# A change to a kernel

A Trainium2 kernel in raw Bass. Each change is traced through the code before it is run; then its result is given, and at the end why.

## The inputs

The reference program's inputs, by name, type and shape:

~~~text
x: float32 [8, 2048, 64]
adj: float32 [8, 2048, 2048]
nodemask: float32 [8, 2048]
L0_gnn_U: float32 [2048, 16]
L0_gnn_w_scale: float32 []
L1_gnn_W0: float32 [64, 128]
L1_gnn_b0: float32 [128]
L1_gnn_W1: float32 [128, 128]
L1_gnn_b1: float32 [128]
L1_gnn_W2: float32 [128, 128]
L1_gnn_b2: float32 [128]
L1_gnn_Wout: float32 [128, 64]
L1_gnn_bout: float32 [64]
L2_gnn_W_neighbors: float32 [64, 64]
L2_gnn_W_self: float32 [64, 64]
L2_gnn_bias: float32 [1, 64]
L3_gnn_kernel: float32 [64, 64]
~~~

## The kernel

This version passes the check below. Parts that the changes do not touch are left out, as marked.

~~~python
from contextlib import ExitStack
import numpy as np
import concourse.bass as bass
from concourse import mybir
def adjacency_stack_kernel(
    nc: bass.Bass,
    x: bass.AP,
    adj: bass.AP,
    nodemask: bass.AP,
    U: bass.AP,
    w_scale: bass.AP,
    W0: bass.AP,
    b0: bass.AP,
    W1: bass.AP,
    b1: bass.AP,
    W2: bass.AP,
    b2: bass.AP,
    Wout: bass.AP,
    bout: bass.AP,
    W_neighbors: bass.AP,
    W_self: bass.AP,
    bias: bass.AP,
    W_l3: bass.AP,
    out: bass.AP,
):
    fp32 = mybir.dt.float32
    bf16 = mybir.dt.bfloat16
    ALU = mybir.AluOpType
    ACT = mybir.ActivationFunctionType
    X = mybir.AxisListType.X
    B, N, C = x.shape
    HID = W1.shape[0]
    R = U.shape[1]
    P = 128
    T = N // P
    G = 4
    NG = T // G
    GN = G * P
    SLOTS = 4
    T_LOADS = T // SLOTS
    K_LOADS = (T - SLOTS) // SLOTS
    LOADS = T_LOADS + K_LOADS
    DMA = 16
    POOL_COLS = [704] + [1216] * (T - 1)
    DEG_EPS = 1e-12
    LN_EPS = 1e-5
    HALF = N // 2
    assert P == 2 * C and HID == P and T == 16 and NG == 4
    with ExitStack() as ctx:
        def sb(name, shape, dt=fp32):
            return ctx.enter_context(nc.sbuf_tensor(name, shape, dt))
        def sem(name):
            return ctx.enter_context(nc.semaphore(name))
        adjT = sb("adjT", [P, T, N])
        rows = sb("rows", [P, SLOTS, N])
        work = sb("work", [P, 3, N])
        ustat = sb("ustat", [P, N], bf16)
        umov = sb("umov", [P, N], bf16)
        xa = sb("xa", [P, T, C])
        xb = sb("xb", [P, T, C])
        w0s = sb("w0s", [P, HID])
        w1 = sb("w1", [P, HID])
        w2 = sb("w2", [P, HID])
# ... lines 64 to 69 left out
        b1b = sb("b1b", [P, HID])
        b2b = sb("b2b", [P, HID])
        boutb = sb("boutb", [P, C])
        biasb = sb("biasb", [P, C])
        wsc = sb("wsc", [P, 1])
        mask = sb("mask", [P, B, T])
# ... lines 76 to 78 left out
        colsum = sb("colsum", [P, T])
# ... lines 80 to 87 left out
        moments = sb("moments", [P, G, 2])
        var = sb("var", [P, G])
        rstd = sb("rstd", [P, G])
        xs = sb("xs", [P, 2, C])
        hT = work[:, 0, :]
        ys = work[:, 0, T * C:2 * T * C].rearrange("p (t c) -> p t c", c=C)
        msg = work[:, 1, :].rearrange("p (t d) -> p t d", d=HID)
        xT = work[:, 1, 0:T * C].rearrange("p (u n) -> p u n", n=P)
        agg = work[:, 2, 0:2 * GN].rearrange("p (s n) -> p s n", n=GN)
        yv = [work[:, 2, 1024 + i * 256:1280 + i * 256].rearrange("p (t c) -> p t c", c=C) for i in range(2)]
        x1m = xb
        x2b = work[:, 0, 0:T * C].rearrange("p (t c) -> p t c", c=C)
        diag = xb[:, :, :].rearrange("p (s t) c -> p s (t c)", s=2)
        adjT_flat = adjT[:, :, :].rearrange("p j i -> p (j i)")
        u_nat = adjT[:, 0, 0:T * R].rearrange("p (t r) -> p t r", r=R)
        u_rest = adjT[:, 1, 0:T * R].rearrange("p (t r) -> p t r", r=R)
        ustat_nat = adjT[:, 2, 0:HALF].bitcast(bf16).rearrange("p (t s r) -> p t s r", s=8, r=R)
        umov_nat = adjT[:, 3, 0:HALF].bitcast(bf16).rearrange("p (t s r) -> p t s r", s=8, r=R)
        ident_b = adjT[:, 4, 0:P // 2].bitcast(bf16)
        ps = ctx.enter_context(nc.psum_tensor("ps", [P, 8, 512], fp32))
# ... lines 108 to 119 left out
        half_summed = sem("half_summed")
        logits_done = sem("logits_done")
        sigmoid_done = sem("sigmoid_done")
        pool_added = sem("pool_added")
        dve_added = sem("dve_added")
# ... lines 125 to 129 left out
        acc_done = sem("acc_done")
        agg_ready = sem("agg_ready")
        hidden_done = sem("hidden_done")
        h_ready = sem("h_ready")
        diag_ready = sem("diag_ready")
        msg_done = sem("msg_done")
        msg_ready = sem("msg_ready")
        post_done = sem("post_done")
        post_read = sem("post_read")
        xT_done = sem("xT_done")
        xT_ready = sem("xT_ready")
        rowsum_ready = sem("rowsum_ready")
        dinv_ready = sem("dinv_ready")
        dinv_set = sem("dinv_set")
        bout_masked = sem("bout_masked")
        x1m_ready = sem("x1m_ready")
# ... lines 146 to 150 left out
        x_ready = sem("x_ready")
# ... lines 152 to 154 left out
        X_L0, X_L1, X_L2, X_L3, X_ALL = 0, NG, 2 * NG, 3 * NG, 4 * NG
        ACC_A, ACC_B, ACC_C, ACC_L2, ACC_L3, ACC_ALL = [i * NG for i in range(6)]
        AGG_L1, AGG_L2, AGG_L3, AGG_ALL = 2, 2 + NG, 2 + 2 * NG, 2 + 3 * NG
        all_rows = adj.rearrange("b n m -> (b n) m")
        def rows_of(b, J):
            at = b * N + J * P
            return all_rows[at:at + P, :] if isinstance(b, int) else all_rows[bass.ds(at, P), :]
        def nodes_of(a, b):
            v = a[b, :, :] if isinstance(b, int) else a[bass.ds(b, 1), :, :].rearrange("a n c -> (a n) c")
            return v.rearrange("(t p) c -> p t c", p=P)
        def T_loaded(b, I):
            return DMA * (b * LOADS + (I // SLOTS + 1))
        def K_loaded(b, J):
            if J >= T - SLOTS:
                return T_loaded(b, J)
            return DMA * (b * LOADS + (T_LOADS + (T - SLOTS - 1 - J) // SLOTS + 1))
        block = ctx.enter_context(nc.Block())
        @block.sync
        def _(sp):
            sp.dma_start(u_nat, U.rearrange("(t p) r -> p t r", p=P)).then_inc(u_loaded, DMA)
            def load_T(b, I):
                if I >= SLOTS:
                    sp.wait_ge(row_flipped, b * 2 * T + 2 * (I - SLOTS + 1))
                    sp.wait_ge(row_summed, b * 2 * T + 2 * (I - SLOTS + 1))
                sp.dma_start(rows[:, I % SLOTS, :], rows_of(b, I)).then_inc(row_loaded[I % SLOTS], DMA)
            def load_K(b, J, src):
                sp.wait_ge(pool_added, b * T + (T - SLOTS - J))
                sp.wait_ge(dve_added, b * T + (T - SLOTS - J))
                sp.wait_ge(half_summed, b * T + (T - SLOTS - J))
                sp.dma_start(rows[:, J % SLOTS, :], src).then_inc(row_loaded[J % SLOTS], DMA)
            def store(b, g):
                sp.wait_ge(x_ready, b * X_ALL + (X_L3 + g + 1))
                sp.dma_start(nodes_of(out, b)[:, g * G:(g + 1) * G, :],
                             xb[:, g * G:(g + 1) * G, :]).then_inc(stored, DMA)
# ... lines 189 to 196 left out
            for dst, src in ((w1, W1), (w2, W2), (wout, Wout)):
                sp.dma_start(dst[:, :], src).then_inc(const_loaded, DMA)
            for dst, src in ((b0b, b0), (b1b, b1), (b2b, b2), (boutb, bout)):
                sp.dma_start(dst[:, :], src.partition_broadcast(P)).then_inc(const_loaded, DMA)
            sp.dma_start(biasb[:, :], bias[0, :].partition_broadcast(P)).then_inc(const_loaded, DMA)
            sp.dma_start(wsc[:, :], w_scale.partition_broadcast(P)).then_inc(const_loaded, DMA)
            sp.dma_start(mask[:, :, :], nodemask).then_inc(const_loaded, DMA)
            for g in range(NG):
                sp.dma_start(xa[:, g * G:(g + 1) * G, :],
                             nodes_of(x, 0)[:, g * G:(g + 1) * G, :]).then_inc(x_loaded, DMA)
            for I in range(SLOTS, T):
                load_T(0, I)
            def batch(b, last, after=B):
                for J in range(T - SLOTS - 1, -1, -1):
                    at = after * N - (N - J * P)
                    load_K(b, J, all_rows[at:at + P, :] if last else all_rows[bass.ds(at, P), :])
                if not last:
                    sp.wait_ge(pool_added, b * T + T)
                    sp.wait_ge(dve_added, b * T + T)
                    sp.wait_ge(half_summed, b * T + T)
                    for I in (1, 2, 3, 0):
                        load_T(b + 1, I)
                    sp.wait_ge(x_ready, b * X_ALL + X_L3)
                    for g in (1, 2, 3, 0):
                        sp.dma_start(xa[:, g * G:(g + 1) * G, :],
                                     nodes_of(x, b + 1)[:, g * G:(g + 1) * G, :]).then_inc(x_loaded, DMA)
                for g in range(NG - 1):
                    if not last:
                        for I in range((g + 1) * G, (g + 2) * G):
                            load_T(b + 1, I)
                    store(b, g)
                store(b, NG - 1)
                sp.wait_ge(stored, (b + 1) * NG * DMA)
                sp.sem_inc(stores_over, 1)
            with sp.Fori(1, B) as after:
# ... lines 232 to 234 left out
        def _(pe):
# ... lines 236 to 245 left out
            def flip_row(b, I):
                pe.wait_ge(row_loaded[I % SLOTS], T_loaded(b, I))
                for h in range(2):
                    if I >= 1:
                        pe.wait_ge(adjT_ready, b * 2 * T + (2 * (I - 1) + h + 1))
                    for j in range(T // 2):
                        last = pe.transpose(ps[:, 4 + 2 * h + j // G, (j % G) * P:(j % G + 1) * P],
                                            rows[:, I % SLOTS, (h * T // 2 + j) * P:(h * T // 2 + j + 1) * P],
                                            ident[:, :])
                    last.then_inc(row_flipped, 1)
            def narrow(bank, g, feats, k):
                for o in range(2):
                    last = pe.matmul(ps[o * C:(o + 1) * C, bank, :], feats[:, k + o, :],
                                     adjT[:, k + o, g * GN:(g + 1) * GN], start=(k == 0), stop=(k + 2 == T))
                return last
            def wide(bank, g, k):
                return pe.matmul(ps[:, bank, :], msg[:, k, :], adjT[:, k, g * GN:(g + 1) * GN],
                                 start=(k == 0), stop=(k + 1 == T))
            def narrow_product(feats, g, bank):
                for k in range(0, T, 2):
                    last = narrow(bank, g, feats, k)
                last.then_inc(acc_done, 1)
            def post(ready, value, lhs, rhs, bank, at=0):
                pe.wait_ge(ready, value)
                for c in range(G):
                    last = pe.matmul(ps[:, bank, at + c * C:at + (c + 1) * C], lhs(c), rhs, start=True, stop=True)
                return last
            def batch(b, is_last):
                def product(i, half):
                    pe.wait_ge(xs_ready, b * T + (i + 1))
                    for o in range(2):
                        g = 2 * half + o
                        last = pe.matmul(ps[o * C:(o + 1) * C, half, :], xs[:, i % 2, :],
                                         work[:, i % 3, g * GN:(g + 1) * GN],
                                         start=(i == 0), stop=(i + 1 == T))
                    if half == 1:
                        last.then_inc(k_used, 1)
                pe.wait_ge(adjT_ready, b * 2 * T + 2 * T)
                for i in range(T):
                    J = T - 1 - i
# ... lines 286 to 303 left out
                def first_two(ready, base, feats, tail):
                    for q in range(NG):
                        pe.wait_ge(ready, base + (q + 1))
                        for g in range(2):
                            for k in range(q * G, (q + 1) * G, 2):
                                last = narrow(g, g, feats, k)
                            if q == NG - 1:
                                last.then_inc(acc_done, 1)
                        if q == 0:
                            tail()
                def hidden(g):
                    pe.wait_ge(agg_ready, b * AGG_ALL + (AGG_L1 + g + 1))
                    pe.wait_ge(diag_ready, b * NG + (g + 1))
                    if g >= 2:
                        pe.wait_ge(h_ready, b * 3 * NG + (g - 1))
                    pe.matmul(ps[:, 4 + g % 2, :], w0s[:, :], agg[:, g % 2, :], start=True, stop=False)
                    pe.matmul(ps[:, 4 + g % 2, :], b0b[:, :], diag[:, g % 2, :],
                              start=False, stop=True).then_inc(hidden_done, 1)
                def message(layer, g, w):
                    pe.wait_ge(h_ready, b * 3 * NG + (layer * NG + g + 1))
                    if g >= 2:
                        pe.wait_ge(msg_ready, b * 2 * NG + (layer * NG + g - 1))
                    for c in range(G):
                        t = g * G + c
                        last = pe.matmul(ps[:, 6 + g % 2, c * HID:(c + 1) * HID], hT[:, t * P:(t + 1) * P], w[:, :],
                                         start=True, stop=True)
                    last.then_inc(msg_done, 1)
                first_two(x_ready, b * X_ALL + X_L0, xa, lambda: None)
                narrow_product(xa, 2, 2)
                hidden(0)
                hidden(1)
                narrow_product(xa, 3, 3)
                hidden(2)
                message(0, 0, w1)
                message(0, 1, w1)
                hidden(3)
                message(0, 2, w1)
                message(0, 3, w1)
                for layer in range(2):
                    for q in range(NG):
                        pe.wait_ge(msg_ready, b * 2 * NG + (layer * NG + q + 1))
                        for g in range(2):
                            for k in range(q * G, (q + 1) * G):
                                last = wide(g, g, k)
                            if q == NG - 1:
                                last.then_inc(acc_done, 1)
                    for g in range(2, NG):
                        for k in range(T):
                            last = wide(g, g, k)
                        last.then_inc(acc_done, 1)
                        if layer == 1 and g == 2:
                            for gg in range(2):
                                out_layer(pe, b, gg)
                    if layer == 0:
                        for g in range(NG):
                            message(1, g, w2)
                out_layer(pe, b, 2)
                first_two(x_ready, b * X_ALL + X_L1, xa, lambda: out_layer(pe, b, 3))
                for v in range(2):
                    for u in range(v * G, (v + 1) * G):
                        last = pe.transpose(ps[:, 6 + v, (u % G) * P:(u % G + 1) * P],
                                            xa[:, 2 * u:2 * u + 2, :].rearrange("p t c -> p (t c)"), ident[:, :])
                    last.then_inc(xT_done, 1)
                def post_L2(g):
                    if g >= 2:
                        pe.wait_ge(post_read, b * X_ALL + (X_L2 + g - 1))
                    pe.wait_ge(xT_ready, b * 2 + (g // 2 + 1))
                    for v in range(G // 2):
                        pe.matmul(ps[:, 4 + g % 2, (G + 2 * v) * C:(G + 2 * v + 2) * C],
                                  xT[:, g * G // 2 + v, :], wss[:, :], start=True, stop=True)
                    post(agg_ready, b * AGG_ALL + (AGG_L2 + g + 1), lambda c: agg[:, g % 2, c * P:(c + 1) * P],
                         wns[:, :], 4 + g % 2).then_inc(post_done, 1)
# ... lines 376 to 383 left out
                def post_L3(g):
                    if g >= 1:
                        pe.wait_ge(post_read, b * X_ALL + (X_L3 + g))
                    post(agg_ready, b * AGG_ALL + (AGG_L3 + g + 1), lambda c: agg[:, g % 2, c * P:(c + 1) * P],
                         wks[:, :], 3).then_inc(post_done, 1)
# ... lines 389 to 407 left out
            def out_layer(pe, b, g):
                if g >= 2:
                    pe.wait_ge(post_read, b * X_ALL + (X_L1 + g - 1))
                post(h_ready, b * 3 * NG + (2 * NG + g + 1), lambda c: hT[:, (g * G + c) * P:(g * G + c + 1) * P],
                     wout[:, :], 4 + g % 2).then_inc(post_done, 1)
# ... lines 413 to 419 left out
        def _(act):
# ... lines 421 to 425 left out
            def keep_row(b, I):
                for h in range(2):
                    act.wait_ge(row_flipped, b * 2 * T + (2 * I + h + 1))
                    act.activation(adjT[:, h * T // 2:(h + 1) * T // 2, I * P:(I + 1) * P],
                                   ps[:, 4 + 2 * h:6 + 2 * h, :].rearrange("p a (j n) -> p (a j) n", n=P),
                                   ACT.Copy).then_inc(adjT_ready, 1)
            def batch(b, is_last):
                def scale_features(i):
                    J = T - 1 - i
                    act.wait_ge(d_ready, b * T + (i + 1))
                    if i == 0:
                        act.wait_ge(x_loaded, (b + 1) * (NG * DMA))
                    if i >= 2:
                        act.wait_ge(k_used, b * T + (i - 1))
                    act.activation(xs[:, i % 2, :], xa[:, J, :], ACT.Copy, scale=dl0[:, J:J + 1]).then_inc(xs_ready, 1)
                for i in range(T):
# ... lines 442 to 447 left out
                    J = T - 1 - i
                    act.wait_ge(row_loaded[J % SLOTS], K_loaded(b, J))
                    if i == 0:
                        act.wait_ge(dve_added, b * T + 1)
                    act.activation(ps[:, 2:4, :].rearrange("p a n -> p (a n)"), rows[:, J % SLOTS, HALF:N], ACT.Copy,
                                   accum_out=rowpart[:, 1, J:J + 1]).then_inc(half_summed, 1)
                    act.wait_ge(half_summed, b * T + (i + 1))
                scale_features(T - 1)
                act.wait_ge(k_used, b * T + T)
                for half in range(2):
                    act.activation(agg[:, half, :], ps[:, half, :], ACT.Copy).then_inc(agg_ready, 1)
                def keep_agg(acc, g, bank):
                    act.wait_ge(acc_done, b * ACC_ALL + (acc + g + 1))
                    act.activation(agg[:, g % 2, :], ps[:, bank, :], ACT.Copy).then_inc(agg_ready, 1)
                def relu(src, g):
                    act.activation(hT[:, g * GN:(g + 1) * GN], ps[:, src, :], ACT.Relu).then_inc(h_ready, 1)
                keep_agg(ACC_A, 0, 0)
                keep_agg(ACC_A, 1, 1)
                for g in range(2):
                    act.wait_ge(hidden_done, b * NG + (g + 1))
                    relu(4 + g, g)
                keep_agg(ACC_A, 2, 2)
                keep_agg(ACC_A, 3, 3)
                for g in range(2, NG):
                    act.wait_ge(hidden_done, b * NG + (g + 1))
                    relu(4 + g % 2, g)
                for acc in (ACC_B, ACC_C):
                    for g in range(NG):
                        act.wait_ge(acc_done, b * ACC_ALL + (acc + g + 1))
                        relu(g, g)
                keep_agg(ACC_L2, 0, 0)
                keep_agg(ACC_L2, 1, 1)
                for v in range(2):
                    act.wait_ge(xT_done, b * 2 + (v + 1))
                    act.activation(xT[:, v * G:(v + 1) * G, :], ps[:, 6 + v, :].rearrange("p (u n) -> p u n", n=P),
                                   ACT.Copy).then_inc(xT_ready, 1)
                for g in range(2, NG):
                    act.wait_ge(post_done, b * X_ALL + (X_L2 + g - 1))
                    keep_agg(ACC_L2, g, g)
                for g in range(NG):
                    if g >= 2:
                        act.wait_ge(post_done, b * X_ALL + (X_L3 + g - 1))
                    keep_agg(ACC_L3, g, g % 3)
                    if not is_last:
# ... lines 492 to 499 left out
        def _(dve):
            steps = [0]
            def link(instruction):
                steps[0] += 1
                instruction.then_inc(dve_step, 1)
                dve.wait_ge(dve_step, steps[0])
            def restart():
                dve.sem_clear(dve_step)
                steps[0] = 0
# ... lines 509 to 521 left out
            restart()
            def sum_row(b, I):
                dve.wait_ge(row_loaded[I % SLOTS], T_loaded(b, I))
                dve.reduce_sum(rowpart[:, 0, I:I + 1], rows[:, I % SLOTS, 0:HALF], X).then_inc(row_summed, 2)
            def over(stat):
                return stat.unsqueeze(2).to_broadcast([P, G, C])
            def layer_norm(b, base, g, dst):
                y = yv[g % 2]
                for c in range(G):
                    last = dve.bn_stats(stats[:, c, :], y[:, c, :])
                link(last)
                for c in range(G):
                    last = dve.bn_aggr(moments[:, c, :], stats[:, c, :])
                link(last)
                dve.tensor_scalar(var[:, :], moments[:, :, 1], LN_EPS, None, ALU.add).then_inc(var_ready, 1)
                dve.wait_ge(rstd_ready, b * X_ALL + (base + g + 1))
                for c in range(G):
                    last = dve.tensor_scalar(dst[:, g * G + c, :], y[:, c, :], moments[:, c, 0:1], rstd[:, c:c + 1],
                                             ALU.subtract, ALU.mult)
                last.then_inc(x_ready, 1)
                dve.wait_ge(x_ready, b * X_ALL + (base + g + 1))
            def batch(b, is_last):
                def add_row(i):
                    J = T - 1 - i
                    if i == 0:
                        dve.wait_ge(adjT_ready, b * 2 * T + 2 * T)
                    if i >= 3:
                        dve.wait_ge(k_used, b * T + (i - 2))
                    dve.wait_ge(row_loaded[J % SLOTS], K_loaded(b, J))
                    cut = POOL_COLS[i]
                    dve.tensor_add(work[:, i % 3, cut:N], rows[:, J % SLOTS, cut:N],
                                   adjT[:, J, cut:N]).then_inc(dve_added, 1)
                add_row(0)
                for i in range(T):
                    J = T - 1 - i
# ... lines 557 to 574 left out
                def result(base, g, bank):
                    dve.wait_ge(post_done, b * X_ALL + (base + g + 1))
                    return ps[:, bank, 0:G * C].rearrange("p (t c) -> p t c", c=C)
                def seen(base, g):
                    dve.wait_ge(post_read, b * X_ALL + (base + g + 1))
                def grp(a, g):
                    return a[:, g * G:(g + 1) * G]
# ... lines 582 to 588 left out
                def diag_of(g):
                    if g >= 2:
                        dve.wait_ge(hidden_done, b * NG + (g - 1))
                    dve.tensor_mul(diag[:, g % 2, :].rearrange("p (t n) -> p t n", n=P),
                                   ident[:, :].unsqueeze(1).to_broadcast([P, G, P]),
                                   grp(rowsum, g).unsqueeze(2).to_broadcast([P, G, P])).then_inc(diag_ready, 1)
                def sum_columns(lo, hi):
                    for j in range(lo, hi):
                        last = dve.reduce_sum(colsum[:, j:j + 1], adjT[:, j, :], X)
                    return last
                def keep_message(layer, g, biases):
                    dve.wait_ge(msg_done, b * 2 * NG + (layer * NG + g + 1))
                    dve.tensor_add(msg[:, g * G:(g + 1) * G, :], ps[:, 6 + g % 2, :].rearrange("p (t d) -> p t d", d=HID),
                                   biases[:, :].unsqueeze(1).to_broadcast([P, G, HID])).then_inc(msg_ready, 1)
                diag_of(0)
                diag_of(1)
                sum_columns(0, 5)
                diag_of(2)
                diag_of(3)
                for g in range(NG):
                    keep_message(0, g, b1b)
                sum_columns(5, T - 1)
                link(sum_columns(T - 1, T))
                zero, safe, keep = tiny[:, 0, :], tiny[:, 1, :], tiny[:, 2, :]
                link(dve.tensor_scalar(zero, colsum[:, :], 0.0, None, ALU.is_equal))
                link(dve.tensor_add(safe, colsum[:, :], zero))
                link(dve.reciprocal(safe, safe))
                link(dve.tensor_scalar(keep, zero, -1.0, 1.0, ALU.mult, ALU.add))
                link(dve.tensor_mul(invdeg[:, :], safe, keep))
                link(dve.tensor_scalar(safe, rowsum[:, :], 1.0, None, ALU.add))
                link(dve.tensor_scalar(keep, safe, 0.0, None, ALU.is_gt))
                dve.tensor_scalar(safe, safe, 1e-37, None, ALU.max).then_inc(rowsum_ready, 1)
                dve.wait_ge(dinv_ready, b + 1)
                dve.tensor_mul(dinv[:, :], dinv[:, :], keep).then_inc(dinv_set, 1)
                dve.wait_ge(dinv_set, b + 1)
                dve.wait_ge(acc_done, b * ACC_ALL + (ACC_B + NG))
                for g in range(NG):
                    keep_message(1, g, b2b)
                mask_b = mask[:, b, :] if isinstance(b, int) else \
                    mask[:, bass.ds(b, 1), :].rearrange("p a t -> p (a t)")
                for g in range(NG):
                    r = result(X_L1, g, 4 + g % 2)
                    dve.tensor_mul(yv[g % 2], r, over(grp(mask_b, g))).then_inc(post_read, 1)
                    seen(X_L1, g)
                    if g == 0:
                        dve.wait_ge(x1m_ready, b + 1)
                    link(dve.tensor_add(yv[g % 2], yv[g % 2], x1m[:, g * G:(g + 1) * G, :]))
                    layer_norm(b, X_L1, g, xa)
                for g in range(NG):
                    r = result(X_L2, g, 4 + g % 2)
                    link(dve.tensor_mul(yv[g % 2], r, over(grp(invdeg, g))))
                    dve.tensor_add(yv[g % 2], yv[g % 2], ps[:, 4 + g % 2, G * C:2 * G * C]
                                   .rearrange("p (t c) -> p t c", c=C)).then_inc(post_read, 1)
                    seen(X_L2, g)
                    dve.wait_ge(x2b_ready, b * NG + (g + 1))
# ... lines 644 to 653 left out
                    sum_row(b + 1, (NG - 1) * G)
                post_L3(b, NG - 1, result, seen, grp)
                if not is_last:
                    for I in range((NG - 1) * G + 1, T):
                        sum_row(b + 1, I)
                restart()
            def post_L3(b, g, result, seen, grp):
                r = result(X_L3, g, 3)
                dve.tensor_mul(yv[g % 2], r, over(grp(dinv, g))).then_inc(post_read, 1)
                seen(X_L3, g)
                link(dve.scalar_tensor_tensor(yv[g % 2], yv[g % 2], 0.0, xb[:, g * G:(g + 1) * G, :], ALU.max, ALU.add))
                layer_norm(b, X_L3, g, xb)
            for I in range(T):
# ... lines 667 to 671 left out
        def _(pool):
            pool.memset(wss[:, :], 0.0).then_inc(wss_cleared, 1)
            pool.memset(ident[:, :], 0.0).then_inc(ident_step, 1)
            pool.wait_ge(ident_step, 1)
            pool.affine_select(out=ident[:, :], in_=ident[:, :], compare_op=ALU.not_equal, fill=1.0, base=0,
                               pattern=[[-1, P]], channel_multiplier=1).then_inc(ident_step, 1)
            pool.wait_ge(ident_step, 2)
            pool.tensor_copy(ident_b, ident[:, :]).then_inc(ident_step, 1)
            def power(dst, base, cols, done):
                pool.tensor_tensor(dst, base, neghalf[:, 0:cols], ALU.pow).then_inc(done, 1)
            def batch(b, is_last):
                def add_row(i):
                    J = T - 1 - i
                    if i >= 3:
                        pool.wait_ge(k_used, b * T + (i - 2))
                    pool.wait_ge(row_loaded[J % SLOTS], K_loaded(b, J))
                    cut = POOL_COLS[i]
                    pool.tensor_add(work[:, i % 3, 0:cut], rows[:, J % SLOTS, 0:cut],
                                    adjT[:, J, 0:cut]).then_inc(pool_added, 1)
# ... lines 691 to 693 left out
                for i in range(T):
                    J = T - 1 - i
                    pool.wait_ge(deg_ready, b * T + (i + 1))
                    power(dl0[:, J:J + 1], deg[:, J:J + 1], 1, d_ready)
                    if i + 2 < T:
                        add_row(i + 2)
                def norm(base, g):
                    pool.wait_ge(var_ready, b * X_ALL + (base + g + 1))
                    power(rstd[:, :], var[:, :], G, rstd_ready)
                def add_bias(g):
                    pool.wait_ge(x_ready, b * X_ALL + (X_L1 + g + 1))
                    pool.tensor_add(x2b[:, g * G:(g + 1) * G, :], xa[:, g * G:(g + 1) * G, :],
                                    biasb[:, :].unsqueeze(1).to_broadcast([P, G, C])).then_inc(x2b_ready, 1)
                for g in range(NG):
                    norm(X_L0, g)
                pool.wait_ge(rowsum_ready, b + 1)
                power(dinv[:, :], tiny[:, 1, :], T, dinv_ready)
                pool.wait_ge(hidden_done, (b + 1) * NG)
                mask_b = mask[:, b, :] if isinstance(b, int) else \
                    mask[:, bass.ds(b, 1), :].rearrange("p a t -> p (a t)")
                pool.wait_ge(x_ready, b * X_ALL + (X_L0 + NG))
                pool.tensor_mul(x1m[:, :, :], boutb[:, :].unsqueeze(1).to_broadcast([P, T, C]),
                                mask_b.unsqueeze(2).to_broadcast([P, T, C])).then_inc(bout_masked, 1)
                pool.wait_ge(bout_masked, b + 1)
                pool.tensor_add(x1m[:, :, :], x1m[:, :, :], xa[:, :, :]).then_inc(x1m_ready, 1)
                for g in range(NG):
                    norm(X_L1, g)
                    if g >= 1:
                        add_bias(g - 1)
                add_bias(NG - 1)
                for g in range(NG):
                    norm(X_L2, g)
                    if g == 0:
                        pool.wait_ge(dinv_set, b + 1)
                    pool.wait_ge(x_ready, b * X_ALL + (X_L2 + g + 1))
                    pool.tensor_mul(ys[:, g * G:(g + 1) * G, :], xb[:, g * G:(g + 1) * G, :],
                                    dinv[:, g * G:(g + 1) * G].unsqueeze(2).to_broadcast([P, G, C]))\
                        .then_inc(ys_ready, 1)
                    pool.wait_ge(acc_done, b * ACC_ALL + (ACC_L2 + g + 1))
                    for k in range(g * G, (g + 1) * G):
                        block_kk = adjT_flat[:, k * (N + P):k * (N + P) + P]
# ... lines 735 to 742 left out
CONSTS = 8 + 3 + 4 + 2 + 1
_INS = ['x', 'adj', 'nodemask', 'L0_gnn_U', 'L0_gnn_w_scale', 'L1_gnn_W0', 'L1_gnn_b0', 'L1_gnn_W1', 'L1_gnn_b1',
        'L1_gnn_W2', 'L1_gnn_b2', 'L1_gnn_Wout', 'L1_gnn_bout', 'L2_gnn_W_neighbors', 'L2_gnn_W_self',
        'L2_gnn_bias', 'L3_gnn_kernel']
def kernel(**inputs):
# ... lines 748 to 751 left out
    for name in _INS:
# ... lines 753 to 758 left out
        args.append(nc.dram_tensor(f"in_{name}", a.shape, mybir.dt.from_np(a.dtype), kind="ExternalInput").ap())
    shape = inputs['x'].shape
    args.append(nc.dram_tensor("out_x", shape, mybir.dt.float32, kind="ExternalOutput").ap())
# ... lines 762 to 765 left out
~~~

## The check

Each version is built for the chip and then run in the instruction-level simulator with its race detector on. The run must end, and the outputs must be finite and agree with the reference within bounds. A version can fail by a data race, a semaphore race, a deadlock, NaN or inf, wrong values, a read of memory that it has not written, or a refusal by the build. The simulator fills memory that was never written with NaN and refuses most reads of bytes that still belong to an earlier tile.

## Change 1, to the kernel above

~~~diff
--- before.py
+++ after.py
@@ -24,6 +24,7 @@
     out: bass.AP,
 ):
     fp32 = mybir.dt.float32
+    fp32r = mybir.dt.float32r
     bf16 = mybir.dt.bfloat16
     ALU = mybir.AluOpType
     ACT = mybir.ActivationFunctionType
@@ -40,8 +41,14 @@
     T_LOADS = T // SLOTS
     K_LOADS = (T - SLOTS) // SLOTS
     LOADS = T_LOADS + K_LOADS
+    HI_SLOTS, LO_SLOTS = 4, 3
+    TILES = NG * T // 2
+    LO_POOL = TILES // LO_SLOTS
+    LO_DVE = TILES - LO_POOL
     DMA = 16
     POOL_COLS = [704] + [1216] * (T - 1)
+    ACT_COLS = 9
+    POOL_NORMS = [17, 26]
     DEG_EPS = 1e-12
     LN_EPS = 1e-5
     HALF = N // 2
@@ -52,8 +59,15 @@
         def sem(name):
             return ctx.enter_context(nc.semaphore(name))
         adjT = sb("adjT", [P, T, N])
+        rows_at = nc.sbuf_base
         rows = sb("rows", [P, SLOTS, N])
+        work_at = nc.sbuf_base
         work = sb("work", [P, 3, N])
+        assert work_at == rows_at + SLOTS * N * 4
+        adj_hi = nc.alloc_sbuf_tensor_at("adj_hi", [P, HI_SLOTS, 2, GN], fp32r, offset=rows_at)
+        adj_lo = nc.alloc_sbuf_tensor_at("adj_lo", [P, LO_SLOTS, 2, GN], fp32r, offset=rows_at + HI_SLOTS * 2 * GN * 4)
+        msg_hi = nc.alloc_sbuf_tensor_at("msg_hi", [P, T, HID], fp32r, offset=work_at + N * 4)
+        msg_lo = nc.alloc_sbuf_tensor_at("msg_lo", [P, T, HID], fp32r, offset=work_at + 2 * N * 4)
         ustat = sb("ustat", [P, N], bf16)
         umov = sb("umov", [P, N], bf16)
         xa = sb("xa", [P, T, C])
@@ -91,13 +105,15 @@
         xs = sb("xs", [P, 2, C])
         hT = work[:, 0, :]
         ys = work[:, 0, T * C:2 * T * C].rearrange("p (t c) -> p t c", c=C)
-        msg = work[:, 1, :].rearrange("p (t d) -> p t d", d=HID)
         xT = work[:, 1, 0:T * C].rearrange("p (u n) -> p u n", n=P)
-        agg = work[:, 2, 0:2 * GN].rearrange("p (s n) -> p s n", n=GN)
-        yv = [work[:, 2, 1024 + i * 256:1280 + i * 256].rearrange("p (t c) -> p t c", c=C) for i in range(2)]
+        agg = work[:, 2, HALF:HALF + 2 * GN].rearrange("p (s n) -> p s n", n=GN)
+        yv = [work[:, 2, i * G * C:(i + 1) * G * C].rearrange("p (t c) -> p t c", c=C) for i in range(2)]
+        yv_L1 = [rows[:, SLOTS - 1, HALF + i * G * C:HALF + (i + 1) * G * C].rearrange("p (t c) -> p t c", c=C)
+                 for i in range(2)]
         x1m = xb
         x2b = work[:, 0, 0:T * C].rearrange("p (t c) -> p t c", c=C)
         diag = xb[:, :, :].rearrange("p (s t) c -> p s (t c)", s=2)
+        msg = diag
         adjT_flat = adjT[:, :, :].rearrange("p j i -> p (j i)")
         u_nat = adjT[:, 0, 0:T * R].rearrange("p (t r) -> p t r", r=R)
         u_rest = adjT[:, 1, 0:T * R].rearrange("p (t r) -> p t r", r=R)
@@ -133,7 +149,14 @@
         h_ready = sem("h_ready")
         diag_ready = sem("diag_ready")
         msg_done = sem("msg_done")
+        msg_whole = sem("msg_whole")
+        msg_hi_ready = sem("msg_hi_ready")
         msg_ready = sem("msg_ready")
+        hi_ready = sem("hi_ready")
+        lo_dve_ready = sem("lo_dve_ready")
+        lo_pool_ready = sem("lo_pool_ready")
+        tile_used = sem("tile_used")
+        columns_summed = sem("columns_summed")
         post_done = sem("post_done")
         post_read = sem("post_read")
         xT_done = sem("xT_done")
@@ -162,6 +185,19 @@
         def nodes_of(a, b):
             v = a[b, :, :] if isinstance(b, int) else a[bass.ds(b, 1), :, :].rearrange("a n c -> (a n) c")
             return v.rearrange("(t p) c -> p t c", p=P)
+        def hi_free(b, layer, n):
+            if n >= HI_SLOTS:
+                return b * 2 * TILES + (layer * TILES + n - HI_SLOTS + 1)
+            last = max(m for m in range(TILES) if m % HI_SLOTS == n % HI_SLOTS)
+            return b * 2 * TILES + (last + 1) if layer else None
+        def lo_free(b, layer, n):
+            if n >= LO_SLOTS:
+                return b * 2 * TILES + (layer * TILES + n - LO_SLOTS + 1)
+            last = max(m for m in range(TILES) if m % LO_SLOTS == n % LO_SLOTS)
+            return b * 2 * TILES + (last + 1) if layer else None
+        def piece(n):
+            g, u = n // (T // 2), n % (T // 2)
+            return adjT[:, 2 * u:2 * u + 2, g * GN:(g + 1) * GN]
         def T_loaded(b, I):
             return DMA * (b * LOADS + (I // SLOTS + 1))
         def K_loaded(b, J):
@@ -211,9 +247,7 @@
                     at = after * N - (N - J * P)
                     load_K(b, J, all_rows[at:at + P, :] if last else all_rows[bass.ds(at, P), :])
                 if not last:
-                    sp.wait_ge(pool_added, b * T + T)
-                    sp.wait_ge(dve_added, b * T + T)
-                    sp.wait_ge(half_summed, b * T + T)
+                    sp.wait_ge(acc_done, b * ACC_ALL + (ACC_C + NG))
                     for I in (1, 2, 3, 0):
                         load_T(b + 1, I)
                     sp.wait_ge(x_ready, b * X_ALL + X_L3)
@@ -258,9 +292,23 @@
                     last = pe.matmul(ps[o * C:(o + 1) * C, bank, :], feats[:, k + o, :],
                                      adjT[:, k + o, g * GN:(g + 1) * GN], start=(k == 0), stop=(k + 2 == T))
                 return last
-            def wide(bank, g, k):
-                return pe.matmul(ps[:, bank, :], msg[:, k, :], adjT[:, k, g * GN:(g + 1) * GN],
-                                 start=(k == 0), stop=(k + 1 == T))
+            def wide_piece(b, layer, n):
+                g, u, h, l = n // (T // 2), n % (T // 2), n % HI_SLOTS, n % LO_SLOTS
+                first = layer * TILES + n + 1
+                pe.wait_ge(hi_ready, b * 2 * TILES + first)
+                if l == LO_SLOTS - 1:
+                    pe.wait_ge(lo_pool_ready, b * 2 * LO_POOL + (layer * LO_POOL + n // LO_SLOTS + 1))
+                else:
+                    pe.wait_ge(lo_dve_ready, b * 2 * LO_DVE + (layer * LO_DVE + n - n // LO_SLOTS + 1))
+                for o in range(2):
+                    k = 2 * u + o
+                    pe.matmul(ps[:, g, :], msg_hi[:, k, :], adj_hi[:, h, o, :], start=(k == 0), stop=False)
+                    pe.matmul(ps[:, g, :], msg_hi[:, k, :], adj_lo[:, l, o, :], start=False, stop=False)
+                    last = pe.matmul(ps[:, g, :], msg_lo[:, k, :], adj_hi[:, h, o, :], start=False, stop=(k + 1 == T))
+                last.then_inc(tile_used, 1)
+                if u == T // 2 - 1:
+                    pe.wait_ge(tile_used, b * 2 * TILES + first)
+                    pe.sem_inc(acc_done, 1)
             def narrow_product(feats, g, bank):
                 for k in range(0, T, 2):
                     last = narrow(bank, g, feats, k)
@@ -322,7 +370,7 @@
                 def message(layer, g, w):
                     pe.wait_ge(h_ready, b * 3 * NG + (layer * NG + g + 1))
                     if g >= 2:
-                        pe.wait_ge(msg_ready, b * 2 * NG + (layer * NG + g - 1))
+                        pe.wait_ge(msg_whole, b * 2 * NG + (layer * NG + g - 1))
                     for c in range(G):
                         t = g * G + c
                         last = pe.matmul(ps[:, 6 + g % 2, c * HID:(c + 1) * HID], hT[:, t * P:(t + 1) * P], w[:, :],
@@ -335,28 +383,20 @@
                 narrow_product(xa, 3, 3)
                 hidden(2)
                 message(0, 0, w1)
+                hidden(3)
                 message(0, 1, w1)
-                hidden(3)
-                message(0, 2, w1)
-                message(0, 3, w1)
-                for layer in range(2):
-                    for q in range(NG):
-                        pe.wait_ge(msg_ready, b * 2 * NG + (layer * NG + q + 1))
-                        for g in range(2):
-                            for k in range(q * G, (q + 1) * G):
-                                last = wide(g, g, k)
-                            if q == NG - 1:
-                                last.then_inc(acc_done, 1)
-                    for g in range(2, NG):
-                        for k in range(T):
-                            last = wide(g, g, k)
-                        last.then_inc(acc_done, 1)
-                        if layer == 1 and g == 2:
-                            for gg in range(2):
-                                out_layer(pe, b, gg)
-                    if layer == 0:
-                        for g in range(NG):
-                            message(1, g, w2)
+                for layer, w in enumerate((w1, w2)):
+                    if layer == 1:
+                        message(1, 0, w)
+                        message(1, 1, w)
+                    for n in range(TILES):
+                        if n < T // 2 and n % 2 == 0:
+                            pe.wait_ge(msg_ready, b * 2 * NG + (layer * NG + n // 2 + 1))
+                        wide_piece(b, layer, n)
+                        if n in (1, 3):
+                            message(layer, n // 2 + 2, w)
+                        if layer == 1 and n % (T // 2) == 2 and n > T // 2:
+                            out_layer(pe, b, n // (T // 2) - 1)
                 out_layer(pe, b, 2)
                 first_two(x_ready, b * X_ALL + X_L1, xa, lambda: out_layer(pe, b, 3))
                 for v in range(2):
@@ -461,8 +501,15 @@
                     act.activation(agg[:, g % 2, :], ps[:, bank, :], ACT.Copy).then_inc(agg_ready, 1)
                 def relu(src, g):
                     act.activation(hT[:, g * GN:(g + 1) * GN], ps[:, src, :], ACT.Relu).then_inc(h_ready, 1)
+                def sum_columns(lo, hi):
+                    for j in range(lo, hi):
+                        act.activation(adj_hi[:, 0:2, :, :].rearrange("p s a n -> p (s a n)"), adjT[:, j, :], ACT.Copy,
+                                       accum_out=colsum[:, j:j + 1]).then_inc(columns_summed, 1)
+                        act.wait_ge(columns_summed, b * ACT_COLS + (j + 1))
+                sum_columns(0, 6)
                 keep_agg(ACC_A, 0, 0)
                 keep_agg(ACC_A, 1, 1)
+                sum_columns(6, ACT_COLS)
                 for g in range(2):
                     act.wait_ge(hidden_done, b * NG + (g + 1))
                     relu(4 + g, g)
@@ -471,10 +518,31 @@
                 for g in range(2, NG):
                     act.wait_ge(hidden_done, b * NG + (g + 1))
                     relu(4 + g % 2, g)
-                for acc in (ACC_B, ACC_C):
-                    for g in range(NG):
-                        act.wait_ge(acc_done, b * ACC_ALL + (acc + g + 1))
-                        relu(g, g)
+                def round_adj(layer, n):
+                    free = hi_free(b, layer, n)
+                    if free is not None:
+                        act.wait_ge(tile_used, free)
+                    act.activation(adj_hi[:, n % HI_SLOTS, :, :], piece(n), ACT.Copy).then_inc(hi_ready, 1)
+                def round_msg(layer, g):
+                    act.wait_ge(msg_whole, b * 2 * NG + (layer * NG + g + 1))
+                    act.activation(msg_hi[:, g * G:(g + 1) * G, :].rearrange("p t d -> p (t d)"), msg[:, g % 2, :],
+                                   ACT.Copy).then_inc(msg_hi_ready, 1)
+                for layer, acc in enumerate((ACC_B, ACC_C)):
+                    for n in range(TILES):
+                        round_adj(layer, n)
+                        if layer == 1 and n == 2:
+                            act.wait_ge(acc_done, b * ACC_ALL + (ACC_B + NG))
+                            relu(NG - 1, NG - 1)
+                        if layer == 0 and n < NG:
+                            round_msg(layer, n)
+                        if layer == 1 and 2 <= n < 2 + NG:
+                            round_msg(layer, n - 2)
+                        g = n // (T // 2) - 1
+                        if n % (T // 2) == 2 and g >= 0:
+                            act.wait_ge(acc_done, b * ACC_ALL + (acc + g + 1))
+                            relu(g, g)
+                act.wait_ge(acc_done, b * ACC_ALL + (ACC_C + NG))
+                relu(NG - 1, NG - 1)
                 keep_agg(ACC_L2, 0, 0)
                 keep_agg(ACC_L2, 1, 1)
                 for v in range(2):
@@ -525,7 +593,7 @@
                 dve.reduce_sum(rowpart[:, 0, I:I + 1], rows[:, I % SLOTS, 0:HALF], X).then_inc(row_summed, 2)
             def over(stat):
                 return stat.unsqueeze(2).to_broadcast([P, G, C])
-            def layer_norm(b, base, g, dst):
+            def layer_norm(b, base, g, dst, yv=yv):
                 y = yv[g % 2]
                 for c in range(G):
                     last = dve.bn_stats(stats[:, c, :], y[:, c, :])
@@ -598,17 +666,25 @@
                     return last
                 def keep_message(layer, g, biases):
                     dve.wait_ge(msg_done, b * 2 * NG + (layer * NG + g + 1))
-                    dve.tensor_add(msg[:, g * G:(g + 1) * G, :], ps[:, 6 + g % 2, :].rearrange("p (t d) -> p t d", d=HID),
-                                   biases[:, :].unsqueeze(1).to_broadcast([P, G, HID])).then_inc(msg_ready, 1)
+                    if g >= 2:
+                        dve.wait_ge(msg_ready, b * 2 * NG + (layer * NG + g - 1))
+                    dve.tensor_add(msg[:, g % 2, :].rearrange("p (t d) -> p t d", d=HID),
+                                   ps[:, 6 + g % 2, :].rearrange("p (t d) -> p t d", d=HID),
+                                   biases[:, :].unsqueeze(1).to_broadcast([P, G, HID])).then_inc(msg_whole, 1)
+                def rest_of_adj(layer, n):
+                    dve.wait_ge(hi_ready, b * 2 * TILES + (layer * TILES + n + 1))
+                    free = lo_free(b, layer, n)
+                    if free is not None:
+                        dve.wait_ge(tile_used, free)
+                    dve.tensor_sub(adj_lo[:, n % LO_SLOTS, :, :], piece(n),
+                                   adj_hi[:, n % HI_SLOTS, :, :].bitcast(fp32)).then_inc(lo_dve_ready, 1)
                 diag_of(0)
                 diag_of(1)
-                sum_columns(0, 5)
+                sum_columns(ACT_COLS, T - 3)
                 diag_of(2)
                 diag_of(3)
-                for g in range(NG):
-                    keep_message(0, g, b1b)
-                sum_columns(5, T - 1)
-                link(sum_columns(T - 1, T))
+                link(sum_columns(T - 3, T))
+                dve.wait_ge(columns_summed, (b + 1) * ACT_COLS)
                 zero, safe, keep = tiny[:, 0, :], tiny[:, 1, :], tiny[:, 2, :]
                 link(dve.tensor_scalar(zero, colsum[:, :], 0.0, None, ALU.is_equal))
                 link(dve.tensor_add(safe, colsum[:, :], zero))
@@ -621,19 +697,19 @@
                 dve.wait_ge(dinv_ready, b + 1)
                 dve.tensor_mul(dinv[:, :], dinv[:, :], keep).then_inc(dinv_set, 1)
                 dve.wait_ge(dinv_set, b + 1)
-                dve.wait_ge(acc_done, b * ACC_ALL + (ACC_B + NG))
-                for g in range(NG):
-                    keep_message(1, g, b2b)
-                mask_b = mask[:, b, :] if isinstance(b, int) else \
-                    mask[:, bass.ds(b, 1), :].rearrange("p a t -> p (a t)")
-                for g in range(NG):
-                    r = result(X_L1, g, 4 + g % 2)
-                    dve.tensor_mul(yv[g % 2], r, over(grp(mask_b, g))).then_inc(post_read, 1)
-                    seen(X_L1, g)
-                    if g == 0:
-                        dve.wait_ge(x1m_ready, b + 1)
-                    link(dve.tensor_add(yv[g % 2], yv[g % 2], x1m[:, g * G:(g + 1) * G, :]))
-                    layer_norm(b, X_L1, g, xa)
+                for layer, biases in enumerate((b1b, b2b)):
+                    for n in range(TILES):
+                        if n % LO_SLOTS < LO_SLOTS - 1:
+                            rest_of_adj(layer, n)
+                        if layer == 0 and n < NG:
+                            keep_message(layer, n, biases)
+                        if layer == 1 and 1 <= n < 1 + NG:
+                            keep_message(layer, n - 1, biases)
+                        g = n // (T // 2) - 2
+                        if layer == 1 and n % (T // 2) == 0 and g >= 0:
+                            post_L1(b, g, result, seen, grp)
+                post_L1(b, 2, result, seen, grp)
+                post_L1(b, 3, result, seen, grp)
                 for g in range(NG):
                     r = result(X_L2, g, 4 + g % 2)
                     link(dve.tensor_mul(yv[g % 2], r, over(grp(invdeg, g))))
@@ -657,6 +733,16 @@
                     for I in range((NG - 1) * G + 1, T):
                         sum_row(b + 1, I)
                 restart()
+            def post_L1(b, g, result, seen, grp):
+                mask_b = mask[:, b, :] if isinstance(b, int) else \
+                    mask[:, bass.ds(b, 1), :].rearrange("p a t -> p (a t)")
+                r = result(X_L1, g, 4 + g % 2)
+                dve.tensor_mul(yv_L1[g % 2], r, over(grp(mask_b, g))).then_inc(post_read, 1)
+                seen(X_L1, g)
+                if g == 0:
+                    dve.wait_ge(x1m_ready, b + 1)
+                link(dve.tensor_add(yv_L1[g % 2], yv_L1[g % 2], x1m[:, g * G:(g + 1) * G, :]))
+                layer_norm(b, X_L1, g, xa, yv_L1)
             def post_L3(b, g, result, seen, grp):
                 r = result(X_L3, g, 3)
                 dve.tensor_mul(yv[g % 2], r, over(grp(dinv, g))).then_inc(post_read, 1)
@@ -708,19 +794,41 @@
                     norm(X_L0, g)
                 pool.wait_ge(rowsum_ready, b + 1)
                 power(dinv[:, :], tiny[:, 1, :], T, dinv_ready)
-                pool.wait_ge(hidden_done, (b + 1) * NG)
+                def rest_of_msg(layer, g):
+                    pool.wait_ge(msg_hi_ready, b * 2 * NG + (layer * NG + g + 1))
+                    pool.tensor_sub(msg_lo[:, g * G:(g + 1) * G, :].rearrange("p t d -> p (t d)"), msg[:, g % 2, :],
+                                    msg_hi[:, g * G:(g + 1) * G, :].rearrange("p t d -> p (t d)").bitcast(fp32))\
+                        .then_inc(msg_ready, 1)
+                def rest_of_adj(layer, n):
+                    pool.wait_ge(hi_ready, b * 2 * TILES + (layer * TILES + n + 1))
+                    free = lo_free(b, layer, n)
+                    if free is not None:
+                        pool.wait_ge(tile_used, free)
+                    pool.tensor_sub(adj_lo[:, n % LO_SLOTS, :, :], piece(n),
+                                    adj_hi[:, n % HI_SLOTS, :, :].bitcast(fp32)).then_inc(lo_pool_ready, 1)
                 mask_b = mask[:, b, :] if isinstance(b, int) else \
                     mask[:, bass.ds(b, 1), :].rearrange("p a t -> p (a t)")
-                pool.wait_ge(x_ready, b * X_ALL + (X_L0 + NG))
-                pool.tensor_mul(x1m[:, :, :], boutb[:, :].unsqueeze(1).to_broadcast([P, T, C]),
-                                mask_b.unsqueeze(2).to_broadcast([P, T, C])).then_inc(bout_masked, 1)
-                pool.wait_ge(bout_masked, b + 1)
-                pool.tensor_add(x1m[:, :, :], x1m[:, :, :], xa[:, :, :]).then_inc(x1m_ready, 1)
-                for g in range(NG):
+                for layer in range(2):
+                    for g in range(NG):
+                        rest_of_msg(layer, g)
+                        if g == 1:
+                            rest_of_adj(layer, LO_SLOTS - 1)
+                    for n in range(2 * LO_SLOTS - 1, TILES, LO_SLOTS):
+                        rest_of_adj(layer, n)
+                        if layer == 1 and n == 2 * LO_SLOTS - 1:
+                            pool.wait_ge(msg_ready, (b + 1) * 2 * NG)
+                            pool.tensor_mul(x1m[:, :, :], boutb[:, :].unsqueeze(1).to_broadcast([P, T, C]),
+                                            mask_b.unsqueeze(2).to_broadcast([P, T, C])).then_inc(bout_masked, 1)
+                        if layer == 1 and n == 3 * LO_SLOTS - 1:
+                            pool.wait_ge(bout_masked, b + 1)
+                            pool.tensor_add(x1m[:, :, :], x1m[:, :, :], xa[:, :, :]).then_inc(x1m_ready, 1)
+                        if layer == 1 and n in POOL_NORMS:
+                            norm(X_L1, POOL_NORMS.index(n))
+                for g in range(len(POOL_NORMS), NG):
                     norm(X_L1, g)
-                    if g >= 1:
-                        add_bias(g - 1)
-                add_bias(NG - 1)
+                    add_bias(g - len(POOL_NORMS))
+                for g in range(NG - len(POOL_NORMS), NG):
+                    add_bias(g)
                 for g in range(NG):
                     norm(X_L2, g)
                     if g == 0:
~~~

### Trace

1. Hunks in order.
- Constants: `fp32r`, `HI_SLOTS, LO_SLOTS = 4, 3`, `TILES` = 32, `LO_POOL` = 10, `LO_DVE` = 22, `ACT_COLS` = 9, `POOL_NORMS`.
- Four fp32r aliases: `adj_hi`, `adj_lo` over `rows`; `msg_hi`, `msg_lo` over `work[:, 1]` and `work[:, 2]`.
- `agg` moves to `work[:, 2, 1024:2048]`, `yv` to `work[:, 2, 0:512]`, `yv_L1` is new in `rows[:, 3, 1024:1536]`, `msg = diag` (in `xb`).
- Seven new semaphores; helpers `hi_free`, `lo_free`, `piece`.
- SP: the next batch's `load_T` waits on `acc_done`.
- PE: `wide_piece` replaces `wide` (banks 0 to 3); `message` waits on `msg_whole`; `hidden(3)` moves before `message(0, 1)`; new layer loop.
- ACT: `sum_columns`, `round_adj`, `round_msg`, moved `relu`.
- DVE: `keep_message` writes `msg[:, g % 2]`; `rest_of_adj`; `post_L1`.
- Pool: `rest_of_msg`, `rest_of_adj`; waits on `hidden_done` and `x_ready` removed; `x1m` and `norm` moved.

2. Alias bytes per partition. `rows` is 4 × 8192 B. `adj_hi` takes bytes 0 to 16384 (slots 0, 1), `adj_lo` 16384 to 28672 (slot 2, first half of slot 3). `yv_L1` starts at 24576 + 4096 = 28672, clear of `adj_lo`. `msg_hi` is 8192 B, all of `work[:, 1]`. `msg_lo` is all of `work[:, 2]`, so it covers both `agg` and `yv`. No new space is taken.

3. Counts. Pool handles n = 2, 5, ..., 29: ten pieces. PE waits `lo_pool_ready` for `n // 3 + 1`: n = 2 gives 1, n = 29 gives 10. For DVE, `n - n // 3 + 1`: n = 0 gives 1, n = 3 gives 3, n = 31 gives 22. `acc_done` gains 1 at n = 7, 15, 23, 31, four per layer, matching `ACC_B`, `ACC_C`. `hi_free` for layer 1, n = 0 is 29, that is PE piece 28, the last user of slot 0; that piece also waited for its low part, so the readers of slot 0 are done.

4. ACT `sum_columns` writes `adj_hi[:, 0:2]`, which is `rows` slot 0. The last readers of that slot are the adds of J = 0 on Pool and DVE. `act.wait_ge(k_used, b * T + T)` precedes the write; the PE lines that tie `k_used` to the adds (286 to 303) are left out. Each write is followed by a wait on `columns_summed`, and DVE waits for 9 before it reads `colsum`.

5. `msg_lo` over `agg`: Pool's first `rest_of_msg` waits `msg_hi_ready` ≥ 1. ACT issues `round_msg(0, 0)` after `act.wait_ge(hidden_done, ...)` for 4, so every `hidden` read of `agg` has completed. The removed Pool waits are covered the same way: `x1m` is written in layer 1, after `pool.wait_ge(msg_ready, (b + 1) * 2 * NG)`, when all reads of `msg` are over.

6. `msg = diag`: does `keep_message(0, g)` overwrite a slot that `hidden` still reads? `hidden(g)` reads `diag[:, g % 2, :]` in its second matmul. The PE order is `hidden(2)`, `message(0, 0, w1)`, `hidden(3)`, `message(0, 1, w1)`. `keep_message(0, 0)` writes slot 0 after `msg_done` ≥ 1, an increment on a matmul issued after `hidden(2)`. `keep_message(0, 1)` writes slot 1 after `msg_done` ≥ 2, issued after `hidden(3)`. The Trainium skill, "PSUM — Partial Sum Buffer", states that matmuls start and complete in program order, so the reorder of `hidden(3)` closes this. For g ≥ 2, `dve.wait_ge(msg_ready, ... g - 1)` covers Pool's read and, through `msg_hi_ready`, ACT's.

7. Layer 1 rewrite of `msg_hi`, `msg_lo`, `hT`. `round_msg(1, 0)` waits `msg_whole` ≥ 5, which needs `msg_done` ≥ 5 from `message(1, 0)`, issued after all layer 0 pieces. `relu(0, 0)` in layer 1 (n = 10) waits for piece 7, issued after `message(1, 2)` and `message(1, 3)`. Bank 6 in `message(1, 0)` was last read by `keep_message(0, 2)`; PE waited `msg_ready` ≥ 3 at n = 4. These close.

8. Deadlock, layer 0. ACT `round_msg(0, 2)` needs `keep_message(0, 2)`, which needs `message(0, 2)` after PE piece 1. Piece 1 needs `hi_ready` 2, `lo_dve_ready` 2, `msg_ready` 1, all produced earlier in each queue. Piece 2 needs Pool's `rest_of_adj(0, 2)`, placed after `rest_of_msg(0, 1)`, and `hi_ready` 3, issued before `round_msg(0, 2)`. DVE `rest_of_adj(0, 3)` needs `hi_ready` 4 and `tile_used` 1; PE piece 3 follows, then `message(0, 3)`. DVE `rest_of_adj(0, 4)` needs `round_adj(0, 4)`, after `round_msg(0, 3)`, after `keep_message(0, 3)`, which DVE issued before it. No cycle.

9. Deadlock, layer 1. ACT shifts `round_msg` by two: `round_msg(1, 2)` follows `round_adj(1, 4)`. Pool's order is msg 0, msg 1, adj 2, msg 2, msg 3. ACT `round_adj(1, 3)` follows `round_msg(1, 0)`, which needs `keep_message(1, 0)` after DVE piece 1: available. `round_adj(1, 5)` waits for PE piece 1 and follows `round_msg(1, 2)`; `keep_message(1, 2)` follows DVE piece 3, which needs `round_adj(1, 3)` and PE piece 0. `keep_message(1, 3)` follows DVE piece 4 and `message(1, 3)` after PE piece 3. All resolve. `post_L1(0)` after DVE piece 16 waits for `norm` after Pool piece 17, which needs PE pieces 13 and 14 only. `post_L1(1)` after piece 24 and the `norm` after Pool piece 26 need PE pieces 22 and 23, both fed already.

10. `out_layer` calls. The condition `n % 8 == 2 and n > 8` holds at n = 10, 18, 26, giving g = 0, 1, 2. The context line `out_layer(pe, b, 2)` remains after the loop, and `first_two` adds g = 3. That is five calls and five `post_done` increments per batch for `X_L1`, where the passing code makes four (0, 1, 2, 3) and `X_L2 - X_L1` is 4.

11. Consequence. With b = 0, the calls raise `post_done` to 5, 6, 7, 8 (repeated g = 2) and 9 (g = 3). The first g = 2 call writes bank 4 and reaches 7. `post_L1(b, 2)` waits `post_done` ≥ 7, then `dve.tensor_mul(yv_L1[0], r, ...)` reads `ps[:, 4, 0:256]`. The repeated call waits only `post_read` ≥ 5 and `h_ready` ≥ 11, both met before the first call, and rewrites the same columns. Is the read ordered with it? DVE reaches `post_L1(b, 2)` after `rest_of_adj(1, 31)`, whose waits reach PE piece 28 at most. PE runs piece 31, then the repeated write, and nothing from DVE's read (`post_read` = 7) is awaited. The read and the write are unordered. The same page warns that two engines on one bank and quadrant at the same time collide.

12. Later effects. `post_L1(b, 3)` waits `post_done` ≥ 8, met by the repeated call, and reads bank 5 with no order against `out_layer(pe, b, 3)`. Every later `post_done` wait is one early, so wrong values follow. These waits have one in-order incrementer, and they come after the bank 4 conflict. Whether the build accepts ACT, DVE and Pool writes to fp32r, the Trainium skill does not say.

13. Weighing. The aliases, counts and queues close. The duplicated `out_layer(pe, b, 2)` leaves an unordered PE write and DVE read of bank 4 on every schedule in the first batch, ahead of the shifted `post_done` waits. The forecast is a data race on PSUM.

Verdict before the run: it fails with a data race (chance of passing: 3 in 100).

### Result

The version failed with a data race.

~~~text
PsumBankConflict: PSUM bank conflict (core 0): PE WRITE(ps) and the earlier DVE READ(ps) both use PSUM bank 4, partitions 0-31, and nothing orders them: the earlier instruction is DVE instruction #264 and engine PE is only synchronized with DVE instructions through #263.
Prior Instruction I-6083 : DVE TensorTensor out=[dt.float32@rows_set+7168:[[8192, 128], [1, 256]]] in=[dt.float32@ps_set+2048:[[4096, 128], [1, 256]], dt.float32@mask_set:R[DVE_tmp_6086][[128, 128], [1, 4], [0, 64]]] op=AluOpType.mult  update:S[post_read]++1
Current Instruction I-2221 :  PE Matmult wait:S[h_ready]>=R[PE_tmp_2150] out=[dt.float32@ps_set+2048:[[4096, 128], [1, 64]]] in=[dt.float32@wout_set:[[64, 128], [1, 64]], dt.float32@work_set+1024:[[6144, 128], [1, 128]]] start_tensor_calc=True stop_tensor_calc=True tile_size=(128, 128) tile_position=(0, 0) 
~~~

## Trying a fix

Steps 10 and 11 found it: I-2221 reads `work_set+1024`, node tile 8, so it is `out_layer(pe, b, 2)`, repeated after the loop; I-6083 is the bank 4 read in `post_L1`. The same look at lifetimes shows `load_T(b + 1, 3)` overwriting `yv_L1` after `acc_done` alone, so it needs `x_ready`.

~~~diff
--- before.py
+++ after.py
@@ -250,4 +250,6 @@
                     sp.wait_ge(acc_done, b * ACC_ALL + (ACC_C + NG))
                     for I in (1, 2, 3, 0):
+                        if I == SLOTS - 1:
+                            sp.wait_ge(x_ready, b * X_ALL + X_L2)
                         load_T(b + 1, I)
                     sp.wait_ge(x_ready, b * X_ALL + X_L3)
@@ -398,5 +400,4 @@
                         if layer == 1 and n % (T // 2) == 2 and n > T // 2:
                             out_layer(pe, b, n // (T // 2) - 1)
-                out_layer(pe, b, 2)
                 first_two(x_ready, b * X_ALL + X_L1, xa, lambda: out_layer(pe, b, 3))
                 for v in range(2):
~~~

The loop calls `out_layer` for 0, 1 and 2 and `first_two` calls it for 3, so `post_done` rises by four and bank 4 is written once per result. The load into slot 3 now follows all four `X_L1` norms, which need nothing from the next batch in the printed lines, so a deadlock is unlikely. The left-out flips of the next batch and the accuracy of the fp32r split, untested so far, carry the remaining risk. Chance of passing: 78 in 100.

The patched version passed the check.

The run confirms that one g = 2 call per batch suffices and that fp32r values stay within bounds, on the simulator and not on a chip. The patch cures the bank 4 fault. Its wait before slot 3 was not tested alone. It also holds back the load of slot 0, which follows in `(1, 2, 3, 0)` and needs no such order: that overlap is given up, and loading slot 3 last would keep it.

## Why change 1 failed

The rule is in the check's message and in the Trainium skill, "PSUM — Partial Sum Buffer": two engines must not use one bank and quadrant unordered. Before the change the layer loop called the output layer for g = 0 and 1 only, so the line after it was the sole g = 2 call, and DVE's `post_done` wait ordered the read after it. On a chip an overlap raises `PSUM_COLLISION` and can return wrong data (not run).

The trace in hindsight. The forecast was right. Steps 10 and 11 decided it, given that `post_done` rises by four for `X_L0` in left-out lines.

Step 13 is false in "The aliases, counts and queues close": `load_T(b + 1, 3)` waits only for `acc_done` and rewrites `rows[:, 3, :]`, unordered with `post_L1(b, 2)` and `post_L1(b, 3)` using `yv_L1` (no run showed this). The patched version puts this load behind `sp.wait_ge(x_ready, b * X_ALL + X_L2)`, which does not touch the bank 4 conflict.

Step 4, "The last readers of that slot are the adds of J = 0 on Pool and DVE", omits ACT's `half_summed` read, which ACT itself waits for before it writes; the order with the adds rests on left-out lines.

Step 12's "one early" holds only until the second batch's repeated call, since each batch would add another extra increment; the shift is absent from the patched version. Its fp32r doubt is settled: the build accepts the writes, and the outputs of the patched version agree with the reference within bounds.

To carry over. When calls are moved into a loop under an index condition, list the indices the condition yields and compare them with the calls left standing after the loop. Count the increments per phase against the semaphore's offsets, since a repeated PSUM write reuses a wait that was sized for the first one. When scratch space moves into a load buffer, recheck what the next load into it waits for.
